# A change to a kernel

A Trainium2 kernel in Tile. Each change is traced through the code before it is run; then its result is given, and at the end why.

## The kernel

This version passes the check below. Parts that the changes do not touch are left out, as marked.

~~~python
from contextlib import ExitStack
import concourse.bass as bass
import concourse.tile as tile
from concourse import mybir
from concourse.masks import make_block_diagonal
from concourse._compat import with_exitstack
F32 = mybir.dt.float32
I32 = mybir.dt.int32
U32 = mybir.dt.uint32
AF = mybir.ActivationFunctionType
ALU = mybir.AluOpType
AX = mybir.AxisListType
PSUM = bass.MemoryType.PSUM
DRAM = bass.MemoryType.DRAM
P = 128
H = W = 28
HW = H * W
PW = 30
NPAD = PW * PW
RT = 14
N = RT * W
PTW = RT * PW
K = 16
S = 9
NS = 9
NST = 18
# ... lines 27 to 38 stand in the diff
@with_exitstack
def kernel_body(
    ctx: ExitStack,
    tc: tile.TileContext,
    x: bass.AP,
    wd1: bass.AP,
    cwa1: bass.AP,
    cwb1: bass.AP,
    ws1: bass.AP,
    sk2: bass.AP,
    ks2: bass.AP,
    wsub2: bass.AP,
    konst: bass.AP,
    nhalf: bass.AP,
    ids: bass.AP,
    vec: bass.AP,
    se_w1: bass.AP,
    se_b1: bass.AP,
    se_w2: bass.AP,
    out: bass.AP,
):
    nc = tc.nc
    B, C, _ = x.shape
    NB = C // P
    RED = se_w1.shape[1]
    const = ctx.enter_context(tc.tile_pool(name="const", bufs=1))
    dram = ctx.enter_context(tc.tile_pool(name="dram", bufs=1, space=DRAM))
    small = ctx.enter_context(tc.tile_pool(name="small", bufs=2))
    p_acc = ctx.enter_context(tc.tile_pool(name="p_acc", bufs=1, space=PSUM))
    p_ring = ctx.enter_context(tc.tile_pool(name="p_ring", bufs=7, space=PSUM))
    gmat = const.tile([P, P], F32, name="gmat")
    make_block_diagonal(nc, gmat, 8)
    ctx.enter_context(tc.manual_schedule())
    def bank(name):
# ... lines 73 to 82 stand in the diff
    d_sk = dram.tile([C, S * K], F32, name="d_sk")
    d_ks = dram.tile([C, S * K], F32, name="d_ks")
    d_wa = dram.tile([2 * C, 4 * C], F32, name="d_wa")
    d_wb = dram.tile([C, C], F32, name="d_wb")
    d_sc = dram.tile([1, C], F32, name="d_sc")
    d_fl = dram.tile([1, 1], I32, name="d_fl")
# ... lines 89 to 96 stand in the diff
        t = io.tile([P, NB, HW], F32, tag="xt", name="xt")
        (eng or nc.sync).dma_start(t, x[b].rearrange("(b p) n -> p b n", p=P))
        xs[b] = t
    load_x(0)
    def load(ap, name, eng=None):
        t = const.tile(list(ap.shape), ap.dtype, name=name)
        (eng or nc.sync).dma_start(t, ap)
        return t
    wts = {}
    def load_wd(l, hh, eng=None):
        t = wpool.tile([P, 4, 4, 32], F32, tag=f"wd{hh}", name=f"wd{hh}")
        src = wd1 if l is None else d_wd[l]
        (eng or nc.sync).dma_start(t.rearrange("p a b c -> p (a b c)"), src[:, 512 * hh : 512 * hh + 512])
        wts["wd", hh] = t
    def load_cw(l, hh, eng=None):
        for n, src in (("cwa", cwa1 if l == 0 else d_cwa), ("cwb", cwb1 if l == 0 else d_cwb)):
            t = wpool.tile([P, 4, 4, 32], F32, tag=f"{n}{hh}", name=f"{n}{hh}")
            (eng or nc.sync).dma_start(t.rearrange("p a b c -> p (a b c)"), src[:, 512 * hh : 512 * hh + 512])
            wts[n, hh] = t
    def load_ws(l, hh, eng=None):
        t = wpool.tile([P, NS, C], F32, tag=f"ws{hh}", name=f"ws{hh}")
        eng = eng or nc.sync
        if l == 0:
            eng.dma_start(t, ws1[:, NS * hh : NS * hh + NS, :])
        else:
# ... lines 122 to 141 stand in the diff
    kbias = kst[:, 16:48]
# ... lines 143 to 167 stand in the diff
            sh = const.tile([P, NB], F32, name=f"bnsh{l}")
            rsqrt(sc, va, BN_EPS, NB)
            nc.vector.tensor_mul(sc, sc, ga)
            nc.vector.tensor_mul(sh, mu, sc)
            nc.vector.tensor_sub(sh, be, sh)
            bn.append((sc, sh))
    cst = const.tile([P, 64], F32, name="cst")
    def center(wf, n):
        for c0 in range(0, n, 384):
            w = min(384, n - c0)
            sq = rpool.tile([P, N], F32, tag="xy", name="sq")
            nc.vector.tensor_mul(sq[:, :w], wf[:, c0 : c0 + w], wf[:, c0 : c0 + w])
            ps = bank("sqp")
            nc.tensor.matmul(ps[:, :w], lhsT=nhalf_sb, rhs=sq[:, :w], start=True, stop=True)
            nc.vector.tensor_add(wf[:, c0 : c0 + w], wf[:, c0 : c0 + w], ps[:, :w])
        g = wf.rearrange("p (g k) -> p g k", k=K)
        nc.vector.tensor_reduce(cst[:, : n // K], g, axis=AX.X, op=ALU.add)
        nc.vector.tensor_scalar_mul(cst[:, : n // K], cst[:, : n // K], 1.0 / K)
        nc.vector.tensor_sub(g, g, cst[:, : n // K].unsqueeze(2).to_broadcast([P, n // K, K]))
    nrm = const.tile([P, B + 1, 3, NB], F32, name="nrm")
    gst = {}
    def gn_stats(b, k):
        if k == 0:
            gst[b] = (
                small.tile([P, NB, 2, 6], F32, name="gn_st"),
                small.tile([P, NB, 2], F32, name="gn_mv"),
            )
        st, mv = gst[b]
        for i in range(2):
            nc.vector.bn_stats(st[:, k, i, :], xs[b][:, k, i * (HW // 2) : (i + 1) * (HW // 2)])
        nc.vector.bn_aggr(mv[:, k, :], st[:, k])
    def gn_mean(b):
        st, mv = gst[b]
        ps = bank("gnp")[:, : 2 * NB]
        nc.tensor.matmul(ps, lhsT=gmat, rhs=mv.rearrange("p b t -> p (b t)"), start=True, stop=True)
        gm = small.tile([P, NB, 2], F32, name="gn_gm")
        nc.vector.tensor_copy(gm.rearrange("p b t -> p (b t)"), ps)
        dv = small.tile([P, NB], F32, name="gn_dv")
# ... lines 206 to 208 left out
    def gn_var(b):
        gm, dv = gst.pop(b)
        ps = bank("gnp")[:, :NB]
        nc.tensor.matmul(ps, lhsT=gmat, rhs=dv, start=True, stop=True)
        var = small.tile([P, NB], F32, name="gn_var")
        nc.vector.tensor_add(var, gm[:, :, 1], ps)
        nc.vector.tensor_copy(nrm[:, b, 0, :], gm[:, :, 0])
        rsqrt(nrm[:, b, 1, :], var, GN_EPS, NB)
        nc.gpsimd.tensor_tensor(nrm[:, b, 2, :], nrm[:, b, 0, :], nrm[:, b, 1, :], ALU.mult)
        nc.gpsimd.tensor_scalar(nrm[:, b, 2, :], nrm[:, b, 2, :], -1.0, None, op0=ALU.mult)
    def grid(t):
        return t.rearrange("p (r w) -> p r w", w=PW)
    def gn_apply(b, k, eng=None):
        xt = xs[b]
        (eng or nc.gpsimd).tensor_scalar(
# ... lines 224 to 240 stand in the diff
        for i in range(4):
            bk = bank("lg")
            for c in range(4):
# ... lines 244 to 266 stand in the diff
            nc.scalar.copy(raw[:, N * i : N * i + N], bk[:, :N])
        u["raw", mm] = raw
    def wide_turn(u, mm):
        z = io.tile([P, 4 * N], F32, tag="pb", name="z")
        nc.vector.transpose(z, u["raw", mm])
        mx = small.tile([P, N // 4], F32, name="mx")
        zk = z.rearrange("p (g k) -> p g k", k=K)
        nc.vector.tensor_reduce(mx, zk, axis=AX.X, op=ALU.max)
        u["z", mm] = z, mx
    def wide_sub(u, mm):
        z, mx = u["z", mm]
        zk = z.rearrange("p (g k) -> p g k", k=K)
        nc.vector.tensor_sub(zk, zk, mx.unsqueeze(2).to_broadcast([P, N // 4, K]))
    def wide_back(u, mm):
        z, _ = u.pop(("z", mm))
        nc.vector.transpose(u["raw", mm], z)
    def wide_exp(u, mm):
        raw = u.pop(("raw", mm))
        nc.scalar.activation(raw, raw, AF.Exp, scale=2.0)
        u["e", mm] = [raw[:, N * i : N * i + N] for i in range(4)]
    def num_a(u, mm):
        bs = [bank("na") for _ in range(2)]
        es = u["e", mm]
        for i in range(4):
            for r in range(2):
                nc.tensor.matmul(
                    bs[r][32 * i : 32 * i + 32, :N],
                    lhsT=wts["cwa", u["hh"]][64 * r : 64 * r + 64, mm, i, :],
                    rhs=es[i][64 * r : 64 * r + 64, :],
# ... lines 296 to 306 stand in the diff
            es = u["e", mm]
            for i in range(4):
                for r in range(2):
                    nc.tensor.matmul(
                        bs[r][32 * i : 32 * i + 32, :N],
                        lhsT=wts["cwb", u["hh"]][64 * r : 64 * r + 64, mm, i, :],
                        rhs=es[i][64 * r : 64 * r + 64, :],
                        start=(mm == 0), stop=(mm == 3),
                    )
        u["nb"] = bs
    def split_b(u):
        b0, _ = u["nb"]
        y = rpool.tile([P, N], F32, tag="xy", name="y")
        nc.scalar.activation(y, b0[:, :N], AF.Identity, bias=zero, scale=m_hi)
        xx = rpool.tile([P, N], F32, tag="xy", name="x")
        nc.scalar.activation(xx, b0[:, :N], AF.Identity, bias=zero, scale=m_lo)
        u["xy"] = xx, y
    def join_b(u):
# ... lines 325 to 331 stand in the diff
        u["r"] = r
    def recip_dve(u):
        nc.vector.reciprocal(u["r"], u["r"])
    def mask_of(k):
        if k == 8:
# ... lines 337 to 346 stand in the diff
            accs[o] = p_acc.tile([P, 512], F32, tag="acc", name="acc")
        nc.tensor.matmul(
            accs[o][:, :N], lhsT=wts["ws", u["hh"]][:, k, o * P : (o + 1) * P], rhs=u["q", k],
            start=first, stop=last,
        )
    ys = {}
    def evacuate(l, b, t, o):
        sc, sh = bn[l]
        acc = accs.pop(o)
        if l == 0:
            nc.scalar.activation(
                grid(hpads[o])[:, 1 + RT * t : 1 + RT * t + RT, 1 : W + 1],
                acc[:, :N].rearrange("p (r w) -> p r w", w=W), AF.Relu,
                bias=sh[:, o : o + 1], scale=sc[:, o : o + 1],
            )
        else:
            if (b, "sum") not in ys:
                ys[b, "sum"] = small.tile([P, NB, 2], F32, name="ysum")
            if (b, o) not in ys:
                ys[b, o] = io.tile([P, HW], F32, tag="pc", name="y", bufs=3)
            nc.scalar.activation(
                ys[b, o][:, N * t : N * t + N], acc[:, :N], AF.Identity,
                bias=sh[:, o : o + 1], scale=sc[:, o : o + 1], accum_out=ys[b, "sum"][:, o, t : t + 1],
# ... lines 370 to 385 stand in the diff
        nc.vector.tensor_reduce(csum[:, o : o + 1], c2[:, : S * K], axis=AX.X, op=ALU.max)
        nc.vector.tensor_scalar_mul(c2[:, 512 : 512 + S * K], c2[:, : S * K], -1.0)
        m2 = small.tile([P, 1], F32, name="cm2")
        nc.vector.tensor_reduce(m2, c2[:, 512 : 512 + S * K], axis=AX.X, op=ALU.max)
        nc.vector.tensor_max(csum[:, o : o + 1], csum[:, o : o + 1], m2)
        nc.vector.tensor_reduce(mean, g, axis=AX.X, op=ALU.add)
        nc.vector.tensor_scalar_mul(mean, mean, 1.0 / K)
        nc.vector.tensor_sub(d, g, mean.unsqueeze(2).to_broadcast([P, S, K]))
        nc.vector.tensor_scalar_max(c2[:, 256 : 256 + S * K], c2[:, 256 : 256 + S * K], 0.0)
        pk = small.tile([P, K], F32, name="pk")
        nc.vector.tensor_reduce(
            pk, c2[:, 256 : 256 + S * K].rearrange("p (s k) -> p k s", k=K), axis=AX.X, op=ALU.add
        )
        nc.vector.tensor_reduce(posn[:, o : o + 1], pk, axis=AX.X, op=ALU.max)
# ... lines 400 to 409 stand in the diff
        ge, gt = row[:, 256:512], row[:, 512:768]
        nc.vector.tensor_scalar(ge, row[:, :C], score[:, o : o + 1], None, op0=ALU.is_ge)
        nc.vector.tensor_scalar(gt, row[:, :C], score[:, o : o + 1], None, op0=ALU.is_gt)
        nc.vector.tensor_sub(ge, ge, gt)
        nc.vector.tensor_mul(ge, ge, before[:, o, :])
        nc.vector.tensor_add(ge, ge, gt)
        rf = small.tile([P, 1], F32, name="rf")
        nc.vector.tensor_reduce(rf, ge, axis=AX.X, op=ALU.add)
        ri = small.tile([P, 1], U32, name="ri", bufs=2)
        nc.vector.tensor_copy(ri, rf)
        idx["rank", o] = ri
    def rank_look(o):
        t = const.tile([P, MAPC], U32, name=f"idx{o}")
        nc.gpsimd.indirect_dma_start(
            out=t, out_offset=None, in_=ids,
# ... lines 425 to 430 stand in the diff
        nc.gpsimd.indirect_dma_start(
            out=dst, out_offset=bass.IndirectOffsetOnAxis(ap=c[:, 0:1], axis=0), in_=src, in_offset=None
# ... lines 433 to 455 stand in the diff
        st = pw["st"]
        f = st[:, 512:1536].rearrange("p (g a k) -> p g a k", a=2, k=K)
        for a in range(2):
            nc.vector.tensor_scalar(
                f[:, :, a, :], st[:, :512].rearrange("p (g k) -> p g k", k=K),
                m_wd[:, a : a + 1], None, op0=ALU.mult,
            )
    def prep_wd2():
        st = pw.pop("st")
# ... lines 465 to 475 stand in the diff
        pw["st"] = st
    def prep_cwa():
        st = pw["st"]
        src = st[:, : 32 * S].rearrange("p (g s) -> p g s", s=S)
# ... lines 480 to 486 stand in the diff
        f = st[:, 512:1536].rearrange("p (m i n) -> p m i n", i=4, n=32)
        for m in range(8):
# ... lines 489 to 495 stand in the diff
        ps = bank("sep")[:, :1]
        n = 0
        for k in range(NB):
            for i in range(2):
                nc.tensor.matmul(
                    ps[0:RED], lhsT=w1_sb[:, k, :], rhs=ysum[:, k, i : i + 1],
                    start=(n == 0), stop=(n == 2 * NB - 1),
                )
                n += 1
        hid = small.tile([RED, 1], F32, name="se_hid")
        nc.scalar.activation(hid, ps[0:RED], AF.Relu, bias=b1_sb, scale=1.0 / HW)
        se[b] = hid
    def se_gate(b):
        hid = se[b]
        ps = bank("sep")[:, :NB]
        for k in range(NB):
            nc.tensor.matmul(
                ps[:, k : k + 1], lhsT=w2_sb[:, k * P : (k + 1) * P], rhs=hid, start=True, stop=True
            )
        gt = small.tile([P, NB], F32, name="se_gt")
        for k in range(NB):
            nc.scalar.activation(
                gt[:, k : k + 1], ps[:, k : k + 1], AF.Exp, bias=nb2_sb[:, k : k + 1], scale=-1.0
# ... lines 519 to 522 left out
    def finish(b, k):
        gt = se[b]
        y = ys[b, k]
        xt = xs[b]
        nc.scalar.activation(y, y, AF.Identity, bias=nrm[:, b, 2, k : k + 1], scale=gt[:, k : k + 1])
        nc.vector.scalar_tensor_tensor(y, xt[:, k], nrm[:, b, 1, k : k + 1], y, op0=ALU.mult, op1=ALU.add)
        nc.vector.scalar_tensor_tensor(y, y, 0.0, xt[:, k], op0=ALU.max, op1=ALU.add)
    def store(b, k, dst=None, eng=None):
        (eng or nc.sync).dma_start(out[b, k * P : (k + 1) * P, :] if dst is None else dst, ys.pop((b, k)))
        if k == NB - 1:
            se.pop(b)
            xs.pop(b)
            ys.pop((b, "sum"))
    jobs = {}
    def at(cl, sub, f, *a, **kw):
        jobs.setdefault((cl, sub), []).append((f, a, kw))
    blocks = []
    for l in range(2):
        for b in range(B):
            for t in range(2):
# ... lines 543 to 581 stand in the diff
            g = 8 * (l * B + b)
            k = g + 5
            for t in range(2):
# ... lines 585 to 672 stand in the diff
            nc.gpsimd.dma_start(t, x[bass.ds(it, 1)].rearrange("o (b p) n -> p (o b) n", p=P))
            xs[B] = t
            xp = io.tile([P, NB, NPAD], F32, tag="pa", name="xpad")
            nc.vector.memset(xp.rearrange("p b n -> p (b n)"), 0.0)
            for k in range(NB):
                gn_stats(B, k)
            gn_mean(B)
            gn_var(B)
            for k in range(NB):
                nc.gpsimd.tensor_scalar(
# ... lines 683 to 689 stand in the diff
                    for hp in hpads:
                        nc.vector.memset(hp, 0.0)
                for hh in range(2):
                    load_wd(l, hh)
                    load_cw(l, hh)
                    load_ws(l, hh)
# ... lines 696 to 705 stand in the diff
                            wide_sub(u, mm)
                            wide_back(u, mm)
                            raw = u.pop(("raw", mm))
                            es = []
                            for i in range(4):
                                e = epool.tile([P, N], F32, tag="e", name="e")
# ... lines 712 to 725 stand in the diff
                                lookup(us[hh], s, o, hh == 0 and s == 0, hh == 1 and s == NS - 1)
                        evacuate(l, B, t2, o)
                if l == 0:
                    for o in range(NB):
                        to_home2(B, o)
            se_hidden(B)
            se_gate(B)
            for k in range(NB):
                finish(B, k)
                store(B, k, out[bass.ds(it, 1), k * P : (k + 1) * P, :].rearrange("o p n -> p (o n)"), nc.gpsimd)
_NAMES = ("L0_conv_centroids", "L0_conv_wsub")
def _lay_out(inputs):
# ... lines 738 to 740 left out
    bsz, ch = x.shape[:2]
    arrays = {"in_x": x.reshape(bsz, ch, -1)}
    cent, wsub = f(_NAMES[0] + "1"), f(_NAMES[1] + "1")
    wd = np.zeros((P, 8, 4, 32), np.float32)
    cwa = np.zeros((P, 8, 4, 32), np.float32)
    cwb = np.zeros((P, 8, 4, 32), np.float32)
    ws = np.zeros((P, NST, ch), np.float32)
    ids = np.zeros((ch, MAPC), np.uint32)
    konst = np.zeros((P, 816), np.float32)
    for c0 in range(ch):
        i, a, m, c = digits(c0)
# ... lines 752 to 758 stand in the diff
        ws[32 * i + 8 * c4 : 32 * i + 8 * c4 + 8, NS * hh + 2 * mm + r] = wsub[c0, :8]
        ws[32 * i + rn, NS * hh + 8] = wsub[c0, 8]
# ... lines 761 to 769 stand in the diff
        konst[p, 1] = p % 32 >= 16
# ... lines 771 to 778 stand in the diff
    arrays["in_cwa1"] = cwa.reshape(P, -1)
    arrays["in_cwb1"] = cwb.reshape(P, -1)
    arrays["in_ws1"] = ws
    cent, wsub = f(_NAMES[0] + "2"), f(_NAMES[1] + "2")
    arrays["in_sk2"] = cent.transpose(0, 2, 1).reshape(ch, -1)
    arrays["in_ks2"] = cent.reshape(ch, -1)
    arrays["in_wsub2"] = wsub.reshape(ch, -1)
    arrays["in_konst"] = konst
    arrays["in_nhalf"] = nhalf
    arrays["in_ids"] = ids
    names = [f"L0_conv_bn{l}_{v}" for l in "12" for v in ("gamma", "beta", "mean", "var")] + ["L0_conv_se_b2"]
    arrays["in_vec"] = np.stack([f(n).reshape(-1, P).T for n in names], axis=2)
    for n in ("se_w1", "se_b1", "se_w2"):
        arrays["in_" + n] = f("L0_conv_" + n)
    return {n: np.ascontiguousarray(a) for n, a in arrays.items()}, x.shape
def kernel(**inputs):
# ... lines 795 to 800 left out
    args = [nc.dram_tensor(n, a.shape, _mybir.dt.from_np(a.dtype), kind="ExternalInput").ap() for n, a in arrays.items()]
    flat = arrays["in_x"].shape
    args.append(nc.dram_tensor("out_0_dram", flat, _mybir.dt.float32, kind="ExternalOutput").ap())
# ... lines 804 to 807 left out
~~~

## The check

Each version is built for the chip and then run in the instruction-level simulator with its race detector on. The run must end, and the outputs must be finite and agree with the reference within bounds. A version can fail by a data race, a semaphore race, a deadlock, NaN or inf, wrong values, a read of memory that it has not written, or a refusal by the build. The simulator fills memory that was never written with NaN and refuses most reads of bytes that still belong to an earlier tile. Tile gives a tile its slot at its first write; tiles of one tag take their slots in the order in which the code first writes them, while other ready work may be reordered; a deadlock over slots is found when the kernel is built. The race detector takes semaphore waits and drains, with what follows from them, as order. Queue order serves between TensorE's matmuls and transposes, except in the row-tile case below; on another engine it does not order a compute instruction's write after an earlier compute instruction's read, whatever the distance. It also counts as data races, when nothing orders them, two engines on one PSUM bank and 32-partition quadrant, reads included; two matmuls from different row tiles of one tiling mode into one bank and quadrant; and two Pool instructions in which different Q7 cores both read or both write the same 16 partitions, the cores being counted from each operand's start partition. A wait on an engine's compute instruction covers its earlier compute instructions. Most reads of SBUF or PSUM bytes last written under another tensor's name are refused, padding included.

## Change 1, to the kernel above

~~~diff
--- before.py
+++ after.py
@@ -27,12 +27,18 @@
 GN_EPS = 1e-5
 BN_EPS = 1e-5
 SHIFT = 75.0
-LIM = (-1.0, -1.0)
+LIM = 1.0e36
 CLIM = 64.0
-MAPC = 5
-def digits(slot):
-    ia, m, c = slot >> 5, (slot >> 2) & 7, slot & 3
-    return ia >> 1, ia & 1, m, c
+MAPC = 7
+HROW = NPAD - 1
+NPT = 3
+def digits(h):
+    g, j = h & 7, h >> 3
+    return g >> 1, g & 1, j >> 2, j & 3
+def tap_row(s):
+    dy, dx = divmod(s, 3)
+    return dy + (0, 8, 3)[dx]
+BIAS_ROW = 11
 def rows_of(m, c, a):
     r, c4, mm = c >> 1, 2 * (c & 1) + a, m & 3
     return r, c4, mm, 16 * r + 4 * mm + c4, 16 * (1 - r) + 4 * mm + c4
@@ -73,10 +79,10 @@
         return p_ring.tile([P, 512], F32, tag="ps", name=name)
     def view(t, off, dims):
         return bass.AP(t.tensor, t.offset + off, [list(d) for d in dims])
-    home1 = [dram.tile([C, NPAD], F32, name=f"home1_{b}") for b in range(B)]
-    home2 = [dram.tile([C, NPAD], F32, name=f"home2_{b}") for b in range(B)]
-    home1.append(dram.tile([C, NPAD], F32, name="home1_x"))
-    home2.append(dram.tile([C, NPAD], F32, name="home2_x"))
+    home1 = [dram.tile([C, 2, HROW], F32, name=f"home1_{b}") for b in range(B)]
+    home2 = [dram.tile([C, 2, HROW], F32, name=f"home2_{b}") for b in range(B)]
+    home1.append(dram.tile([C, 2, HROW], F32, name="home1_x"))
+    home2.append(dram.tile([C, 2, HROW], F32, name="home2_x"))
     d_wd = [dram.tile([P, 1024], F32, name=f"d_wd{l}") for l in range(2)]
     d_cwa = dram.tile([P, 1024], F32, name="d_cwa")
     d_cwb = dram.tile([P, 1024], F32, name="d_cwb")
@@ -89,8 +95,8 @@
     nc.scalar.preload_act_table_set("natural_log_exp_and_others")
     io = ctx.enter_context(tc.tile_pool(name="io", bufs=1))
     wpool = ctx.enter_context(tc.tile_pool(name="wpool", bufs=1))
-    epool = ctx.enter_context(tc.tile_pool(name="epool", bufs=17))
-    qpool = ctx.enter_context(tc.tile_pool(name="qpool", bufs=31))
+    epool = ctx.enter_context(tc.tile_pool(name="epool", bufs=24))
+    qpool = ctx.enter_context(tc.tile_pool(name="qpool", bufs=27))
     rpool = ctx.enter_context(tc.tile_pool(name="rpool", bufs=2))
     xs = {}
     def load_x(b, eng=None):
@@ -122,20 +128,18 @@
             eng.dma_start(t[:, 0:8, :], view(d_wa, hh * 8 * P * C, [[C, P], [P * C, 8], [1, C]]))
             eng.dma_start(t[:, 8, :], d_wb[hh * P : hh * P + P, :])
         wts["ws", hh] = t
-    load_wd(None, 0)
     nhalf_sb = load(nhalf, "nhalf_sb")
+    for hh in range(2):
+        load_wd(None, hh)
     kst = load(konst, "kst")
-    load_wd(None, 1)
-    vecs = load(vec, "vecs")
     load_cw(0, 0)
     load_cw(0, 1)
-    load_ws(0, 0)
-    load_ws(0, 1)
+    vecs = load(vec, "vecs", nc.gpsimd)
     w1_sb = const.tile([P, NB, RED], F32, name="w1_sb")
-    nc.sync.dma_start(w1_sb, se_w1.rearrange("(b p) r -> p b r", p=P))
-    w2_sb = load(se_w2, "w2_sb")
+    nc.gpsimd.dma_start(w1_sb, se_w1.rearrange("(b p) r -> p b r", p=P))
+    w2_sb = load(se_w2, "w2_sb", nc.gpsimd)
     b1_sb = const.tile([RED, 1], F32, name="b1_sb")
-    nc.sync.dma_start(b1_sb, se_b1.rearrange("(p o) -> p o", o=1))
+    nc.gpsimd.dma_start(b1_sb, se_b1.rearrange("(p o) -> p o", o=1))
     m_lo, m_hi, zero = kst[:, 0:1], kst[:, 1:2], kst[:, 2:3]
     m_cw = kst[:, 3:7]
     m_wd = kst[:, 7:9]
@@ -143,25 +147,25 @@
     before = kst[:, 48:560].rearrange("p (b n) -> p b n", b=2)
     m_b = kst[:, 560:688].rearrange("p (m n) -> p m n", m=4)
     ones_b = kst[:, 688:816].rearrange("p (m n) -> p m n", m=4)
-    pts = [const.tile([P, 16, PTW], F32, name=f"pt{i}") for i in range(2)]
+    pts = [const.tile([P, 8, PTW], F32, name=f"pt{i}") for i in range(NPT)]
     xpad = io.tile([P, NB, NPAD], F32, tag="pa", name="xpad")
     hpads = [io.tile([P, NPAD], F32, tag="pc", name="hpad", bufs=3) for _ in range(NB)]
-    nc.vector.memset(xpad[:, 0], 0.0)
-    nc.gpsimd.memset(xpad[:, 1], 0.0)
     nc.gpsimd.tensor_scalar(gmat, gmat, 1.0 / 8.0, None, op0=ALU.mult)
     mhalf = const.tile([P, NB], F32, name="mhalf")
     nc.gpsimd.memset(mhalf, -0.5)
+    nc.vector.memset(xpad[:, 0], 0.0)
+    nc.gpsimd.memset(xpad[:, 1], 0.0)
+    nc.vector.memset(pts[0], 1.0)
+    nc.gpsimd.memset(pts[1], 1.0)
     def rsqrt(dst, src, eps, n):
         t = small.tile([P, n], F32, name="rs_t")
         nc.gpsimd.tensor_scalar(t, src, eps, None, op0=ALU.add)
         nc.gpsimd.tensor_tensor(dst, t, mhalf[:, :n], ALU.pow)
     nb2_sb = const.tile([P, NB], F32, name="nb2_sb")
-    wmax = [const.tile([P, 8], F32, name=f"wmax{l}") for l in range(2)]
+    wsum = const.tile([P, 8 * B], F32, name="wsum")
     bn = []
     def setup_bn():
         nc.vector.tensor_scalar_mul(nb2_sb, vecs[:, :, 8], -1.0)
-        for t in wmax:
-            nc.vector.memset(t, 0.0)
         for l in range(2):
             ga, be, mu, va = (vecs[:, :, 4 * l + i] for i in range(4))
             sc = const.tile([P, NB], F32, name=f"bnsc{l}")
@@ -224,17 +228,25 @@
             grid(xpad[:, k])[:, 1 : H + 1, 1 : W + 1], xt[:, k].rearrange("p (r w) -> p r w", w=W),
             nrm[:, b, 0, k : k + 1], nrm[:, b, 1, k : k + 1], op0=ALU.subtract, op1=ALU.mult,
         )
-    def to_home1(b, eng=None):
-        xs.pop(b)
-        (eng or nc.gpsimd).dma_start(home1[b].rearrange("(b p) n -> p b n", p=P), xpad)
-    def patches(u, eng=None):
+    def twice(t):
+        return view(t, 0, [t.ap[0], [1, 2], [1, HROW]])
+    def to_home1(b, k, eng=None):
+        if k == NB - 1:
+            xs.pop(b)
+        (eng or nc.gpsimd).dma_start(home1[b][k * P : (k + 1) * P], twice(xpad[:, k]))
+    def patches(u, p, eng=None):
         hm = (home1 if u["l"] == 0 else home2)[u["b"]]
-        for s in range(S):
-            dy, dx = divmod(s, 3)
-            (eng or nc.sync).dma_start(
-                u["pt"][s::16, :, : PTW - 2],
-                view(hm, 16 * u["hh"] * NPAD + (RT * u["t"] + dy) * PW + dx,
-                     [[32 * NPAD, 8], [NPAD, 16], [1, PTW - 2]]),
+        at0 = ((u["hh"] * P + 8 * 8 * p) * 2) * HROW + RT * u["t"] * PW
+        pt = u["pt", p]
+        eng = eng or nc.sync
+        for dy in range(3):
+            eng.dma_start(
+                pt[dy::8, :, : PTW - 2],
+                view(hm, at0 + dy * PW, [[HROW, 16], [16 * HROW, 8], [1, PTW - 2]]),
+            )
+            eng.dma_start(
+                pt[3 + dy :: 16, :, : PTW - 2],
+                view(hm, at0 + dy * PW + 2, [[2 * HROW, 8], [16 * HROW, 8], [1, PTW - 2]]),
             )
     def logits(u, mm):
         bs = []
@@ -244,23 +256,18 @@
                 nc.tensor.matmul(
                     bk[32 * c : 32 * c + 32, :N].rearrange("p (r w) -> p r w", w=W),
                     lhsT=wts["wd", u["hh"]][32 * i : 32 * i + 32, mm, c, :],
-                    rhs=u["pt"][32 * i : 32 * i + 32, 4 * mm + c, :].rearrange("p (r w) -> p r w", w=PW)[:, :, :W],
+                    rhs=u["pt", mm // 2][32 * i : 32 * i + 32, 4 * (mm % 2) + c, :].rearrange("p (r w) -> p r w", w=PW)[:, :, :W],
                     start=True, stop=True,
                 )
             bs.append(bk)
         u["lg", mm] = bs
     def exps(u, mm):
         es = []
-        wt = small.tile([P, 4], F32, name="wt", bufs=4)
-        for i, bk in enumerate(u.pop(("lg", mm))):
+        for bk in u.pop(("lg", mm)):
             e = epool.tile([P, N], F32, tag="e", name="e")
-            nc.scalar.activation(e, bk[:, :N], AF.Exp, scale=2.0, accum_out=wt[:, i : i + 1])
+            nc.scalar.activation(e, bk[:, :N], AF.Exp, scale=2.0)
             es.append(e)
         u["e", mm] = es
-        u["wt", mm] = wt
-    def watch(u, mm):
-        wm = wmax[u["l"]][:, 4 * (mm % 2) : 4 * (mm % 2) + 4]
-        nc.gpsimd.tensor_tensor(wm, wm, u.pop(("wt", mm)), ALU.add)
     def wide_copy(u, mm):
         raw = io.tile([P, 4 * N], F32, tag="pa", name="raw")
         for i, bk in enumerate(u.pop(("lg", mm))):
@@ -296,11 +303,6 @@
                     start=True, stop=True,
                 )
         u["na", mm] = bs
-    def copy_a(u, mm):
-        for r, bk in enumerate(u.pop(("na", mm))):
-            q = qpool.tile([P, N], F32, tag="q", name="q")
-            nc.scalar.copy(q, bk[:, :N])
-            u["q", 2 * mm + r] = q
     def num_b(u):
         bs = [bank("nb") for _ in range(2)]
         for mm in range(4):
@@ -325,7 +327,10 @@
         _, b1 = u.pop("nb")
         xx, y = u.pop("xy")
         r = rpool.tile([P, N], F32, tag="r", name="r")
-        nc.vector.scalar_tensor_tensor(r, b1[:, :N], m_lo, y, op0=ALU.mult, op1=ALU.add)
+        w = u["w"]
+        nc.vector.scalar_tensor_tensor(
+            r, b1[:, :N], m_lo, y, op0=ALU.mult, op1=ALU.add, accum_out=wsum[:, w : w + 1]
+        )
         q = qpool.tile([P, N], F32, tag="q", name="q")
         nc.vector.scalar_tensor_tensor(q, b1[:, :N], m_hi, xx, op0=ALU.mult, op1=ALU.add)
         u["q", 8] = q
@@ -337,10 +342,23 @@
             return [(xx + 16) % 32 for xx in range(32)]
         mm, r = divmod(k, 2)
         return [16 * (1 - r) + 4 * mm + (xx >> 3) for xx in range(32)]
+    def spread(u, k):
+        rb = rpool.tile([P, N], F32, tag="rb", name="rb", bufs=5)
+        nc.vector.stream_shuffle(rb, u["r"], mask_of(k))
+        u["rb", k] = rb
     def scale_q(u, k):
-        rb = rpool.tile([P, N], F32, tag="rb", name="rb")
-        nc.vector.stream_shuffle(rb, u["r"], mask_of(k))
-        nc.vector.tensor_mul(u["q", k], u["q", k], rb)
+        nc.vector.tensor_mul(u["q", k], u["q", k], u.pop(("rb", k)))
+    def copy_a(u, mm):
+        for r, bk in enumerate(u.pop(("na", mm))):
+            q = qpool.tile([P, N], F32, tag="q", name="q")
+            nc.scalar.copy(q, bk[:, :N])
+            u["q", 2 * mm + r] = q
+    def scale_a(u, mm):
+        for r, bk in enumerate(u.pop(("na", mm))):
+            k = 2 * mm + r
+            q = qpool.tile([P, N], F32, tag="q", name="q")
+            nc.vector.tensor_mul(q, bk[:, :N], u.pop(("rb", k)))
+            u["q", k] = q
     accs = {}
     def lookup(u, k, o, first, last):
         if first:
@@ -370,16 +388,21 @@
             )
     idx = {}
     def to_home2(b, o):
-        nc.gpsimd.indirect_dma_start(
-            out=home2[b], out_offset=bass.IndirectOffsetOnAxis(ap=idx[o][:, 0:1], axis=0),
-            in_=hpads[o], in_offset=None,
-        )
+        for r in range(2):
+            nc.gpsimd.indirect_dma_start(
+                out=home2[b].rearrange("c u n -> (c u) n"),
+                out_offset=bass.IndirectOffsetOnAxis(ap=idx["home", o, r][:, 0:1], axis=0),
+                in_=hpads[o][:, r : r + HROW], in_offset=None,
+            )
     score = const.tile([P, NB], F32, name="score")
     posn = const.tile([P, NB], F32, name="posn")
     csum = const.tile([P, NB], F32, name="csum")
-    def code_spread(o):
+    def code_load(o):
         c2 = io.tile([P, 1568], F32, tag="pb", name="c2")
         nc.gpsimd.dma_start(c2[:, : S * K], sk2[o * P : (o + 1) * P, :])
+        idx["c2"] = c2
+    def code_spread(o):
+        c2 = idx.pop("c2")
         mean = small.tile([P, S], F32, name="cmean")
         g = c2[:, : S * K].rearrange("p (s k) -> p s k", k=K)
         d = c2[:, 256 : 256 + S * K].rearrange("p (s k) -> p s k", k=K)
@@ -400,10 +423,10 @@
     def rank_score(o):
         nc.vector.tensor_reduce(score[:, o : o + 1], hpads[o], axis=AX.X, op=ALU.max)
         nc.vector.tensor_mul(score[:, o : o + 1], score[:, o : o + 1], posn[:, o : o + 1])
-        nc.sync.dma_start(view(d_sc, o * P, [[1, P], [1, 1]]), score[:, o : o + 1])
+        nc.gpsimd.dma_start(view(d_sc, o * P, [[1, P], [1, 1]]), score[:, o : o + 1])
     def rank_row():
         row = io.tile([P, 1568], F32, tag="pb", name="row")
-        nc.sync.dma_start(row[:, :C], view(d_sc, 0, [[0, P], [1, C]]))
+        nc.gpsimd.dma_start(row[:, :C], view(d_sc, 0, [[0, P], [1, C]]))
         idx["row"] = row
     def rank_make(o):
         row = idx["row"]
@@ -425,6 +448,10 @@
             in_offset=bass.IndirectOffsetOnAxis(ap=idx["rank", o][:, 0:1], axis=0),
         )
         idx[o] = t
+        for r in range(2):
+            c = const.tile([P, 1], U32, name=f"hidx{o}{r}")
+            nc.gpsimd.tensor_copy(c, t[:, 5 + r : 6 + r])
+            idx["home", o, r] = c
     def scatter(dst, col, o, src):
         c = small.tile([P, 1], U32, name="sidx", bufs=4)
         nc.gpsimd.tensor_copy(c, idx[o][:, col : col + 1])
@@ -433,23 +460,23 @@
         )
     def prep_codes(o):
         st = io.tile([P, 1568], F32, tag="pb", name="st")
-        nc.sync.dma_start(st[:, : S * K], sk2[o * P : (o + 1) * P, :])
-        nc.sync.dma_start(st[:, 256 : 256 + S * K], ks2[o * P : (o + 1) * P, :])
+        nc.gpsimd.dma_start(st[:, : S * K], sk2[o * P : (o + 1) * P, :])
+        nc.gpsimd.dma_start(st[:, 256 : 256 + S * K], ks2[o * P : (o + 1) * P, :])
         scatter(d_sk, 0, o, st[:, : S * K])
         scatter(d_ks, 1, o, st[:, 256 : 256 + S * K])
     def prep_sub(o, part):
         st = io.tile([P, 1568], F32, tag="pb", name="st")
         n = 4 * C if part < 2 else C
-        nc.sync.dma_start(st[:, :n], wsub2[o * P : (o + 1) * P, part * 4 * C : part * 4 * C + n])
+        nc.gpsimd.dma_start(st[:, :n], wsub2[o * P : (o + 1) * P, part * 4 * C : part * 4 * C + n])
         scatter(d_wa if part < 2 else d_wb, 2 + part, o, st[:, :n])
     pw = {}
     def prep_wd0():
         st = io.tile([P, 1568], F32, tag="pb", name="st")
         nc.gpsimd.memset(st[:, :512], 0.0)
         for s in range(S):
-            nc.sync.dma_start(
-                st[s::16, :512].rearrange("p (a k) -> p a k", k=K),
-                view(d_sk, s * K, [[32 * S * K, 8], [S * K, 32], [1, K]]),
+            nc.gpsimd.dma_start(
+                st[tap_row(s) :: 16, :512].rearrange("p (a k) -> p a k", k=K),
+                view(d_sk, s * K, [[S * K, 8], [8 * S * K, 32], [1, K]]),
             )
         pw["st"] = st
     def prep_wd1():
@@ -465,11 +492,11 @@
         center(st[:, 512:1536], 1024)
         f = st[:, 512:1536].rearrange("p (g n) -> p g n", n=32)
         nc.vector.tensor_sub(f, f, kbias.unsqueeze(1).to_broadcast([P, 32, 32]))
-        nc.sync.dma_start(d_wd[1], st[:, 512:1536])
+        nc.gpsimd.dma_start(d_wd[1], st[:, 512:1536])
     def prep_cw0():
         st = io.tile([P, 1568], F32, tag="pb", name="st")
         for g in range(8):
-            nc.sync.dma_start(
+            nc.gpsimd.dma_start(
                 st[16 * g : 16 * g + 16, : 32 * S].rearrange("p (g s) -> p g s", s=S),
                 view(d_ks, g * 32 * S * K, [[S, K], [S * K, 32], [1, S]]),
             )
@@ -480,7 +507,7 @@
         f = st[:, 512:1536].rearrange("p (g n) -> p g n", n=32)
         for c in range(4):
             nc.vector.tensor_scalar(f[:, :, 8 * c : 8 * c + 8], src[:, :, 0:8], m_cw[:, c : c + 1], None, op0=ALU.mult)
-        nc.sync.dma_start(d_cwa, st[:, 512:1536])
+        nc.gpsimd.dma_start(d_cwa, st[:, 512:1536])
     def prep_cwb():
         st = pw.pop("st")
         src = st[:, : 32 * S].rearrange("p (m i s) -> p m i s", i=4, s=S)
@@ -489,7 +516,7 @@
             nc.vector.tensor_copy(f[:, m], m_b[:, m % 4, :].unsqueeze(1).to_broadcast([P, 4, 32]))
             nc.vector.tensor_mul(f[:, m], f[:, m], src[:, m, :, 8:9].to_broadcast([P, 4, 32]))
             nc.vector.tensor_add(f[:, m], f[:, m], ones_b[:, m % 4, :].unsqueeze(1).to_broadcast([P, 4, 32]))
-        nc.sync.dma_start(d_cwb, st[:, 512:1536])
+        nc.gpsimd.dma_start(d_cwb, st[:, 512:1536])
     se = {}
     def se_hidden(b):
         ysum = ys[b, "sum"]
@@ -543,39 +570,40 @@
                 for hh in range(2):
                     blocks.append({"l": l, "b": b, "t": t, "hh": hh})
     for j, u in enumerate(blocks):
-        u["pt"] = pts[j % 2]
+        g = 2 * j
+        u["w"] = j
         wide = u["l"] == 1 and u["hh"] == 0
-        g = 2 * j
-        at(g - 3, 2.5, patches, u)
         for p in range(2):
+            u["pt", p] = pts[(g + p) % NPT]
+            at(g + p - NPT, 0.5, patches, u, p)
             for q in range(2):
                 mm = 2 * p + q
-                at(g + p, 1.0 + 0.1 * q, logits, u, mm)
+                at(g + p, 0.1 + 0.1 * q, logits, u, mm)
                 if wide and mm == 0:
-                    at(g, 1.02, wide_copy, u, mm)
-                    at(g, 1.03, wide_turn, u, mm)
-                    at(g, 1.04, wide_sub, u, mm)
-                    at(g, 1.05, wide_back, u, mm)
-                    at(g + 1, 0.5, wide_exp, u, mm)
+                    at(g, 0.12, wide_copy, u, mm)
+                    at(g, 1.9, wide_turn, u, mm)
+                    at(g + 1, 0.8, wide_sub, u, mm)
+                    at(g + 1, 0.81, wide_back, u, mm)
+                    at(g + 1, 1.95, wide_exp, u, mm)
                 else:
-                    at(g + p, 1.02 + 0.1 * q, exps, u, mm)
-                    at(g + p, 1.5, watch, u, mm)
-        early, late = ((1, 3), (0, 2)) if wide else ((0, 1), (2, 3))
-        if wide:
-            early, late = (1,), (2, 3, 0)
-        for mm in early:
-            at(g + 1, 0.3, num_a, u, mm)
-            at(g + 1, 0.4, copy_a, u, mm)
-        at(g + 2, 0.1, num_b, u)
-        at(g + 2, 0.15, split_b, u)
-        at(g + 2, 0.2, join_b, u)
-        for mm in late:
-            at(g + 2, 0.3, num_a, u, mm)
-            at(g + 2, 0.4, copy_a, u, mm)
-        at(g + 2, 0.25, recip_dve, u)
-        order = [2 * mm + r for mm in early + late for r in range(2)] + [8]
-        for n, k in enumerate(order):
-            at(g + 2 + (n >= 4), 1.6 if n < 4 else 0.6, scale_q, u, k)
+                    at(g + p, 0.12 + 0.1 * q, exps, u, mm)
+        at(g + 2, 1.3, num_b, u)
+        at(g + 2, 1.4, split_b, u)
+        at(g + 2, 1.5, join_b, u)
+        at(g + 2, 1.6, recip_dve, u)
+        at(g + 2, 1.7, spread, u, 8)
+        at(g + 2, 1.71, scale_q, u, 8)
+        for mm in range(2):
+            at(g + 2, 1.35, num_a, u, mm)
+            at(g + 2, 1.45, copy_a, u, mm)
+            for r in range(2):
+                at(g + 3, 1.8, spread, u, 2 * mm + r)
+                at(g + 3, 1.8, scale_q, u, 2 * mm + r)
+        for mm in range(2, 4):
+            for r in range(2):
+                at(g + 2, 1.8, spread, u, 2 * mm + r)
+            at(g + 3, 1.0, num_a, u, mm)
+            at(g + 3, 1.1, scale_a, u, mm)
     byk = {(u["l"], u["b"], u["t"], u["hh"]): u for u in blocks}
     for l in range(2):
         for b in range(B):
@@ -585,88 +613,90 @@
                 for o in range(2):
                     for hh in range(2):
                         u = byk[l, b, t, hh]
-                        for s in range(NS):
-                            at(k, 2.0, lookup, u, s, o, hh == 0 and s == 0, hh == 1 and s == NS - 1)
+                        for s in (8, 0, 1, 2, 3, 4, 5, 6, 7):
+                            at(k, 2.0, lookup, u, s, o, hh == 0 and s == 8, hh == 1 and s == 7)
                         k += 1
                     at(k, 0.0, evacuate, l, b, t, o)
             if l == 0:
                 if b == 0:
                     for o in range(2):
-                        at(1 + o, 1.9, code_spread, o)
-                        at(g + (11, 13)[o], 0.01, rank_score, o)
-                        at(g + 13, 0.03, rank_make, o)
-                        at(g + 13, 0.04, rank_look, o)
-                        at(g + 13, 0.05, to_home2, b, o)
-                    at(g + 13, 0.02, rank_row)
+                        at(5 + 2 * o, 2.1, code_load, o)
+                        at(6 + 2 * o, 1.9, code_spread, o)
+                        at(g + (11, 13)[o], 0.3, rank_score, o)
+                        at(g + 13, 2.2, rank_make, o)
+                        at(g + 13, 2.3, rank_look, o)
+                        at(g + 13, 2.4, to_home2, b, o)
+                    at(g + 13, 0.4, rank_row)
                 else:
-                    at(g + 11, 0.05, to_home2, b, 0)
-                    at(g + 13, 0.05, to_home2, b, 1)
+                    at(g + 11, 0.3, to_home2, b, 0)
+                    at(g + 13, 0.3, to_home2, b, 1)
                 if b + 1 < B:
-                    at(g, 2.6, load_x, b + 1)
-                    at(g + 1, 1.7, gn_stats, b + 1, 0)
-                    at(g + 2, 1.7, gn_stats, b + 1, 1)
-                    at(g + 2, 2.1, gn_mean, b + 1)
-                    at(g + 3, 2.1, gn_var, b + 1)
+                    at(g - 1 if b else 1, 2.6, load_x, b + 1)
                     for q in range(NB):
-                        at(g + 4, 0.7, gn_apply, b + 1, q)
-                    at(g + 4, 0.8, to_home1, b + 1)
+                        at(g + 1 + 2 * q if b else 3, 1.95, gn_stats, b + 1, q)
+                    at(g + 4, 1.05, gn_mean, b + 1)
+                    at(g + 4, 1.35, gn_var, b + 1)
+                    for q in range(NB):
+                        at(g + 4, 2.0 + 0.1 * q, gn_apply, b + 1, q)
+                        at(g + 4, 2.01 + 0.1 * q, to_home1, b + 1, q)
             else:
                 at(g + 9, 2.6, load_x, b)
                 at(g + 13, 2.1, se_hidden, b)
                 at(g + 14, 2.1, se_gate, b)
                 for q in range(NB):
-                    at(g + 15, 0.05 + 0.6 * q, finish, b, q)
-                    at(g + 15, 0.06 + 0.6 * q, store, b, q)
+                    at(g + 15, 1.9 + 0.01 * q, finish, b, q)
+                    at(g + 15, 1.9 + 0.01 * q, store, b, q)
+    at(2, 0.6, load_ws, 0, 0)
+    at(3, 0.6, load_ws, 0, 1)
     for o in range(2):
         at(18 + o, 2.7, prep_codes, o)
         for part in range(3):
             at(20 + 3 * o + part, 2.7, prep_sub, o, part)
     at(28, 2.7, prep_wd0)
     at(31, 1.9, prep_wd1)
-    at(32, 2.1, prep_wd2)
+    at(32, 1.05, prep_wd2)
     at(34, 2.7, prep_cw0)
     at(37, 1.9, prep_cwa)
     at(39, 1.9, prep_cwb)
     g = 8 * B
-    at(g - 2, 1.9, load_wd, 1, 0)
-    at(g, 1.9, load_wd, 1, 1)
-    at(g - 1, 1.9, load_cw, 1, 0)
-    at(g + 1, 1.9, load_cw, 1, 1)
+    at(g - 2, 0.4, load_wd, 1, 0)
+    at(g, 0.4, load_wd, 1, 1)
+    at(g, 2.2, load_cw, 1, 0)
+    at(g + 2, 2.2, load_cw, 1, 1)
     at(g + 3, 2.2, load_ws, 1, 0)
     at(g + 4, 2.2, load_ws, 1, 1)
     for k in range(NB):
         gn_stats(0, k)
     gn_mean(0)
+    gn_var(0)
+    for k in range(NB):
+        gn_apply(0, k, nc.vector)
+        to_home1(0, k, nc.sync)
+    nc.gpsimd.memset(pts[2], 1.0)
     for hh in range(2):
         center(wts["wd", hh].rearrange("p a b c -> p (a b c)"), 512)
-    gn_var(0)
-    gn_apply(0, 0, nc.vector)
-    gn_apply(0, 1)
-    to_home1(0, nc.sync)
-    nc.gpsimd.memset(pts[0], 1.0)
-    nc.vector.memset(pts[1], 1.0)
-    for hh in range(2):
         nc.gpsimd.dma_start(d_wd[0][:, 512 * hh : 512 * hh + 512], wts["wd", hh].rearrange("p a b c -> p (a b c)"))
     setup_bn()
     for t in hpads:
-        nc.vector.memset(t, 0.0)
+        nc.gpsimd.memset(t, 0.0)
     for key in sorted(jobs):
         for f, a, kw in jobs[key]:
             f(*a, **kw)
     fl = const.tile([P, 4], F32, name="fl")
-    for l in range(2):
-        nc.vector.tensor_reduce(fl[:, l : l + 1], wmax[l], axis=AX.X, op=ALU.max)
-        nc.vector.tensor_scalar(fl[:, l : l + 1], fl[:, l : l + 1], LIM[l], None, op0=ALU.is_gt)
+    ok = small.tile([P, 2, 8 * B], F32, name="ok", bufs=1)
+    nc.vector.tensor_scalar(ok[:, 0], wsum, LIM, None, op0=ALU.is_le)
+    nc.vector.tensor_scalar(ok[:, 1], wsum, 0.0, None, op0=ALU.is_ge)
+    nc.vector.tensor_reduce(fl[:, 0:1], ok.rearrange("p a n -> p (a n)"), axis=AX.X, op=ALU.min)
+    nc.vector.tensor_scalar(fl[:, 0:1], fl[:, 0:1], -1.0, 1.0, op0=ALU.mult, op1=ALU.add)
     nc.vector.tensor_reduce(fl[:, 2:3], csum, axis=AX.X, op=ALU.max)
     nc.vector.tensor_scalar(fl[:, 2:3], fl[:, 2:3], CLIM, None, op0=ALU.is_gt)
-    nc.vector.tensor_add(fl[:, 0:1], fl[:, 0:1], fl[:, 1:2])
     nc.vector.tensor_add(fl[:, 0:1], fl[:, 0:1], fl[:, 2:3])
     nc.vector.memset(fl[:, 3:4], 1.0)
     ps = bank("flp")[:, :1]
     nc.tensor.matmul(ps[0:1], lhsT=fl[:, 3:4], rhs=fl[:, 0:1], start=True, stop=True)
     fi = const.tile([1, 1], I32, name="fi")
     nc.vector.tensor_copy(fi, ps[0:1])
-    rv = nc.values_load(fi[0:1, 0:1], min_val=0, max_val=3 * P, skip_runtime_bounds_check_because="a sum of flags")
+    rv = nc.values_load(fi[0:1, 0:1], min_val=0, max_val=2 * P, skip_runtime_bounds_check_because="a sum of flags")
     with tc.If(rv > 0):
         with tc.For_i(0, B, 1) as it:
             t = io.tile([P, NB, HW], F32, tag="xt", name="xt")
@@ -683,7 +713,8 @@
                     grid(xp[:, k])[:, 1 : H + 1, 1 : W + 1], t[:, k].rearrange("p (r w) -> p r w", w=W),
                     nrm[:, B, 0, k : k + 1], nrm[:, B, 1, k : k + 1], op0=ALU.subtract, op1=ALU.mult,
                 )
-            nc.gpsimd.dma_start(home1[B].rearrange("(b p) n -> p b n", p=P), xp)
+            for k in range(NB):
+                nc.gpsimd.dma_start(home1[B][k * P : (k + 1) * P], twice(xp[:, k]))
             for l in range(2):
                 if l == 0:
                     hpads[:] = [io.tile([P, NPAD], F32, tag="pc", name="hpad", bufs=3) for _ in range(NB)]
@@ -696,10 +727,12 @@
                 for t2 in range(2):
                     us = []
                     for hh in range(2):
-                        u = {"l": l, "b": B, "t": t2, "hh": hh, "pt": pts[hh]}
+                        u = {"l": l, "b": B, "t": t2, "hh": hh, "w": 0}
                         us.append(u)
-                        patches(u)
                         for mm in range(4):
+                            if mm % 2 == 0:
+                                u["pt", mm // 2] = pts[mm // 2]
+                                patches(u, mm // 2)
                             logits(u, mm)
                             wide_copy(u, mm)
                             wide_turn(u, mm)
@@ -712,14 +745,17 @@
                                 nc.scalar.activation(e, raw[:, N * i : N * i + N], AF.Exp, scale=2.0)
                                 es.append(e)
                             u["e", mm] = es
-                            num_a(u, mm)
-                            copy_a(u, mm)
                         num_b(u)
                         split_b(u)
                         join_b(u)
                         recip_dve(u)
-                        for k in range(NS):
-                            scale_q(u, k)
+                        spread(u, 8)
+                        scale_q(u, 8)
+                        for mm in range(4):
+                            for r in range(2):
+                                spread(u, 2 * mm + r)
+                            num_a(u, mm)
+                            scale_a(u, mm)
                     for o in range(2):
                         for hh in range(2):
                             for s in range(NS):
@@ -752,7 +788,8 @@
         r, c4, mm, rn, rs = rows_of(m, c, a)
         hh = m >> 2
         ka = slice(32 * c + 16 * a, 32 * c + 16 * a + 16)
-        wd[32 * i + 16 * a : 32 * i + 16 * a + 9, m, c, 16 * a : 16 * a + 16] = cent[c0].T
+        for s in range(S):
+            wd[32 * i + 16 * a + tap_row(s), m, c, 16 * a : 16 * a + 16] = cent[c0][:, s]
         cwa[ka, m, i, 8 * c4 : 8 * c4 + 8] = cent[c0][:, :8]
         cwb[ka, m, i, rn] = cent[c0][:, 8]
         cwb[ka, m, i, rs] = 1.0
@@ -761,9 +798,8 @@
         konst[ka, 3 + c4] = 1.0
         konst[ka, 560 + 32 * mm + rn] = 1.0
         konst[ka, 688 + 32 * mm + rs] = 1.0
-        n = 32 * m + 4 * (2 * i + a) + c
         wa = (2 * m + r) * 16 + 4 * i + c4
-        ids[n] = (c0, (2 * c + a) * 32 + 4 * m + i, 2 * wa, 2 * wa + 1, hh * P + 32 * i + rn)
+        ids[c0] = (c0, (2 * c + a) * 32 + 4 * m + i, 2 * wa, 2 * wa + 1, hh * P + 32 * i + rn, 2 * c0, 2 * c0 + 1)
     nhalf = np.zeros((P, P), np.float32)
     for p in range(P):
         konst[p, 0] = p % 32 < 16
@@ -771,8 +807,8 @@
         konst[p, 7 + (p // 16) % 2] = 1.0
         for b in range(2):
             konst[p, 48 + 256 * b : 48 + 256 * b + b * P + p] = 1.0
-        nhalf[p, p - p % 16 + 9] = -0.5
-        if p % 16 == 9:
+        nhalf[p, p - p % 16 + BIAS_ROW] = -0.5
+        if p % 16 == BIAS_ROW:
             a = (p // 16) % 2
             konst[p, 16 + 16 * a : 32 + 16 * a] = SHIFT / 2
     arrays["in_wd1"] = wd.reshape(P, -1)
~~~

### Trace

1. Hunks in order.
- Constants: `LIM`, `MAPC = 7`, `HROW = 899`, `NPT = 3`, new `digits`, `tap_row`, `BIAS_ROW = 11`.
- `home1`/`home2` become `[C, 2, HROW]`.
- `epool` 17→24, `qpool` 31→27.
- Loads reordered; some move to gpsimd; `load_ws` becomes a job.
- `pts`: three `[P, 8, PTW]` tiles; memsets move; `wmax` replaced by `wsum`.
- `twice`, `to_home1` per block, new `patches` with `pt[dy::8]`, `pt[3+dy::16]`.
- `logits` index; `exps` loses `accum_out`; `watch` removed.
- `join_b` gains `accum_out`; `spread`, `scale_a`; tag `rb` bufs 5.
- `to_home2`: two indirect DMAs; `code_load` split; `hidx` copies.
- `prep_*` DMAs move to gpsimd; `prep_wd0` indices.
- Job schedule rewritten; prologue; flag; fallback; host layout.

2. Does `patches` match the weights? Block 1 partition `dy+8q` reads offset `q*HROW`: channel `q//2`, copy `q%2`. Rows dy give dx=0, rows 8+dy give dx=1, as `tap_row` says. Block 2 gives rows 3+dy, dx=2. Channel h = hh*128 + 64p + 8*jj + g; `digits` gives j = 16hh+8p+jj, m = 4hh+2p+(jj>>2), c = jj&3, which agrees with `4 * (mm % 2) + c`. Largest offset in a row: 420+60+417 = 897 and 420+62+417 = 899? That last element is index 899 of copy 0, which is element 0 of copy 1, in `home1` written by the same DMA. It is pt column 417 = row 13, column 27, so it is used. It should hold xpad[899], a pad zero; it holds xpad[1], top pad row, also zero. Values agree. Rows 6, 7, 11–15 keep the memset 1.0; row 11 is `BIAS_ROW`. `prep_wd0` reads d_sk row g + 8*(4m+c) = h and `ids[c0][0] = c0`. Closed.

3. `to_home2` writes rows 2c0+r of `(c u) n` from `hpads[o][:, r : r + HROW]`, max column 899. Indices `hidx` are written in `rank_look` (13, 2.3) before (13, 2.4). Image 1, block 8 has `patches` at 13, but reads `home1[1]`, written at (4, 2.01/2.11). Layer-1 patches of image 0 come at 8B−3; with the `prep_*` jobs up to 39 and `load_cw(1)` at 8B, B is at least 5, so that is late enough.

4. Does image 1's evacuate overwrite `hpads` before image 0 is scattered? Image 0 evacuates at k = 7 (t0,o0), 9 (t0,o1), 11, 13. Image 1 (g=8) first evacuates o0 at (15, 0.0), after (13, 2.4). For b≥1, `to_home2` o0 at g+11 precedes the next write at g+15. Ordered by the tile history.

5. PSUM ring, 7 slots, in cluster c. `logits` mm takes 4 banks, freed by `exps` at 0.12; next 4, freed at 0.22. Odd c: `num_a` mm2, mm3 at 1.0 hold 4 banks, freed by `scale_a` at 1.1, whose `rb` were made in the cluster before. Even c: `num_b` 2 banks at 1.3, `num_a` mm0, mm1 4 banks at 1.35: 6 live. `gn_var` at (g+4, 1.35) adds a seventh: block jobs are registered first, so it is traced after them, 7 live, and its reader follows at once. `gn_mean` at 1.05 is freed before. `prep_wd2` at (32, 1.05) frees each `sqp` in turn. The ring just holds.

6. Tag `rb`, 5 slots. At (g+2): `spread` 8, consumed at 1.71; four spreads at 1.8 held to (g+3, 1.1). At (g+3, 1.8) each spread is consumed at once. Peak 4. Tag `r` (2): lives g+2 to g+3. Tag `xy` (2): 1.4 to 1.5; `center` at 1.05 is earlier.

7. Tag `e`, 24 slots. Block j writes 8 at 2j, 8 at 2j+1; mm0, mm1 freed at (2j+2, 1.35), mm2, mm3 at (2j+3, 1.0). At 2j+2 after 0.22: 16 + 8 = 24. At 2j+3 after 0.22: own mm2/mm3 8, next block 16: 24. It fits exactly.

8. Tag `q`, 27 slots. Block j writes 5 at 2j+2 and 4 at (2j+3, 1.1). Lookups: t0 hh0 at g+5, g+7; hh1 at g+6, g+8; t1 hh0 g+9, g+11; hh1 g+10, g+12. Block 0 freed at (7, 2.0), block 1 at 8, block 2 at 11, block 3 at 12. At (7, 1.1): blocks 0, 1, 2 = 27. At 8: blocks 1, 2 plus 5 = 23. At 9: blocks 2, 3 = 18. At 10: +5; at (11, 1.1): blocks 2, 3, 4 = 27. At 12: 3, 4, +5 = 23. Fits. Block 1's last `scale_q` at (5, 1.8) precedes its lookup at 6; block 0's at 3.

9. Tag `pts` reuse: patch g+p is loaded at (g+p−3, 0.5) into the tile read by `logits` at (g+p−3, 0.1/0.2). Ordered after those reads.

10. Tag `pa`, 1 slot, wide blocks. `raw` is written at (g, 0.12), first at g = 8B, after the last `xpad` use at 8(B−2)+4. `wide_exp` at (g+1, 1.95); readers `num_b` (g+2, 1.3), `num_a` 1.35; next `raw` at g+4. Tag `pb`: `z` from (g, 1.9) to (g+1, 0.81). `prep_cwb` pops at (39, 1.9); with B=8 `z` first comes at 64. `c2`: 5→6, 7→8. `row` at (13, 0.4) to 2.2. B is not printed; for smaller B these could meet, untested.

11. Tag `xt`, 1 slot. `load_x(1)` at (1, 2.6); stats for both q at (3, 1.95); applied at g+4, popped at `to_home1` k=1. Next load at g−1 = 7 for b=1, after cluster 4. In layer 1, load at g+9, `finish` and `store` at g+15, next load at g+17. `finish` for q=0 and q=1 at 1.9 and 1.91; `store` pops `se` only at k=1. Tag `pc` (3): y(b,0) written g+7, y(b,1) g+9, stored g+15 at 1.9; y(b+1,0) at (g+15, 0.0) is the third. First: hpads free at 8(B−1)+13 = 8B+5, before y at 8B+7. Holds.

12. Weights: `load_wd(1,0)` at (8B−2, 0.4): last hh0 layer-0 block is j=4B−2, g=8B−4, logits at 8B−4, 8B−3. hh1 block g=8B−2 ends (8B−1); load at (8B, 0.4), needed at 8B+2. `load_cw(1,0)` at (8B, 2.2): last reader (8B−1, 1.0), next (8B+2). hh1: last (8B+1), load (8B+2, 2.2), next 8B+4. `load_ws(0,·)` at 2, 3 precede lookups at 5.

13. Values: `wsum` has 8B columns, each written by `join_b` with w = j < 8B. Sums of exp terms are non-negative; a non-finite entry raises the flag. With `LIM = -1` the passing version always took the fallback, so the fast path now stands alone for the first time. Its logits are centred, less `SHIFT/2` for layer 1; layer 0 is centred with no `kbias` printed. Whether exp overflows, or a sum underflows to 0 (which passes `is_ge` 0 and gives a reciprocal inf), depends on data not printed. `wide` covers only mm0 of hh0, meant for top-ranked channels; rank n now maps to h = n, so ranks 0–31 land in m = 0 (j < 4), as before with `32 * m`.

14. Pool neighbours: `hidx` copy reads `t` written by DMA, same partitions throughout. Removed `watch` carried only `wmax`. SBUF: pts 53,760→40,320 bytes, e +10,976, q −6,272, rb +4,704: these four together shrink by about 4 KB.

15. No certain fault was found; every pool count fits, the PSUM ring, `e` and `q` with no margin. Riskiest is the `patches` read at offset 899, closed by `twice` writing copy 1 with xpad[1] = 0. Remaining risks are overflow in the unguarded fast path, then a slot deadlock. The forecast is a pass.

Verdict before the run: it passes the check (chance of passing: 57 in 100).

### Result

The version passed the check. It also gave the right result on a Trainium2 chip.

## Why change 1 passed

A near version deadlocked:

~~~text
DeadlockException: Deadlock detected!
Tile e_544 (needed by I-545, InstActivation from kernel.py::268) is waiting for a slot of tag 'e' (without tag= or offset=, a tile's tag is its name) of pool 'epool' (bufs=25); all of that tag's slots are held by e_298, e_300, e_302, e_304, e_326, e_328, e_330, e_332, e_360, e_362, e_364, e_366, e_388, e_390, e_392, e_394, e_424, e_426, e_428, e_430, e_452, e_454, e_456, e_458, e_542.
Tile na_586 (needed by I-588, InstMatmult from kernel.py::299) is waiting for a slot of tag 'ps' of pool 'p_ring' (bufs=7); all of that tag's slots are held by lg_527, lg_532, lg_537, lg_550, lg_555, lg_560, lg_565.
[cut]
~~~

From that version to this one (the hunks that bear on the fault; one other is left out):

~~~diff
--- before.py
+++ after.py
@@ -96,6 +96,6 @@
     io = ctx.enter_context(tc.tile_pool(name="io", bufs=1))
     wpool = ctx.enter_context(tc.tile_pool(name="wpool", bufs=1))
-    epool = ctx.enter_context(tc.tile_pool(name="epool", bufs=25))
-    qpool = ctx.enter_context(tc.tile_pool(name="qpool", bufs=25))
+    epool = ctx.enter_context(tc.tile_pool(name="epool", bufs=24))
+    qpool = ctx.enter_context(tc.tile_pool(name="qpool", bufs=27))
     rpool = ctx.enter_context(tc.tile_pool(name="rpool", bufs=2))
     xs = {}
@@ -347,6 +347,11 @@
         nc.vector.stream_shuffle(rb, u["r"], mask_of(k))
         u["rb", k] = rb
-    def scale_b(u):
-        nc.vector.tensor_mul(u["q", 8], u["q", 8], u.pop(("rb", 8)))
+    def scale_q(u, k):
+        nc.vector.tensor_mul(u["q", k], u["q", k], u.pop(("rb", k)))
+    def copy_a(u, mm):
+        for r, bk in enumerate(u.pop(("na", mm))):
+            q = qpool.tile([P, N], F32, tag="q", name="q")
+            nc.scalar.copy(q, bk[:, :N])
+            u["q", 2 * mm + r] = q
     def scale_a(u, mm):
         for r, bk in enumerate(u.pop(("na", mm))):
@@ -588,11 +593,16 @@
         at(g + 2, 1.6, recip_dve, u)
         at(g + 2, 1.7, spread, u, 8)
-        at(g + 2, 1.71, scale_b, u)
-        for mm in range(4):
-            c = g + 3 + mm // 2
+        at(g + 2, 1.71, scale_q, u, 8)
+        for mm in range(2):
+            at(g + 2, 1.35, num_a, u, mm)
+            at(g + 2, 1.45, copy_a, u, mm)
             for r in range(2):
-                at(c - 1, 1.8, spread, u, 2 * mm + r)
-            at(c, 1.0, num_a, u, mm)
-            at(c, 1.1, scale_a, u, mm)
+                at(g + 3, 1.8, spread, u, 2 * mm + r)
+                at(g + 3, 1.8, scale_q, u, 2 * mm + r)
+        for mm in range(2, 4):
+            for r in range(2):
+                at(g + 2, 1.8, spread, u, 2 * mm + r)
+            at(g + 3, 1.0, num_a, u, mm)
+            at(g + 3, 1.1, scale_a, u, mm)
     byk = {(u["l"], u["b"], u["t"], u["hh"]): u for u in blocks}
     for l in range(2):
~~~

The tightest place is tag `e`. A slot comes back only after its last reader (`num_b`, `num_a`), and a slot cycle is a deadlock at build; the counts come from the code and the message. Each ordinary block writes 8 `e` tiles at cluster g and 8 at g+1. `at(g + 2, 1.35, num_a, u, mm)` frees mm 0 and 1 at g+2, and `at(g + 3, 1.0, num_a, u, mm)` frees the rest at g+3. The peak is 16 + 8 = 24, exactly `bufs=24`. `copy_a` permits the early `num_a`: it empties the `na` banks into `q` before the reciprocal exists. With `scale_a` of mm 2 and 3 at (g+3, 1.1), the `q` peak is 27, hence `qpool` at 27.

The near version had `c = g + 3 + mm // 2`, so block 0 freed nothing before (3, 1.0), while block 1 wrote its second 8 tiles earlier in cluster 3: 32 needed, 25 available. The message agrees: six groups of four plus `e_542` hold the slots, and `e_544` is the 26th. Seven `lg` tiles, waiting for their `exps`, fill `p_ring`, so `na_586`, likely block 0's first `num_a`, gets no bank and frees no `e`. That build gives no program. This version also ran right on the chip.

The trace in hindsight. The forecast was right. Step 7 decided it (`e` peak 24 of 24), with steps 5 and 8 (7 of 7 banks, 27 of 27 `q`); these recount correctly. Step 3 is false in "Image 1, block 8 has `patches` at 13": an image has four blocks, so image 1 starts at block 4, with `patches` at (5, 0.5), still after (4, 2.11). Step 10 guessed "B=8"; step 13 rested on unprinted data. The pass settles the `pb` doubt and finite outputs for these inputs. It does not show whether the fallback ran.

To carry over. When a change to a manual job schedule moves the last reader of a pooled tile to another cluster, count the live tiles of that tag at each write against `bufs`. Check too whether that reader needs a PSUM slot held by tiles that wait on the same tag.
